# A change to a kernel

A Trainium2 kernel in Tile. Each change is traced through the code before it is run; then its result is given, and at the end why.

## The kernel

This version passes the check below. Parts that the changes do not touch are left out, as marked.

~~~python
from contextlib import ExitStack
import concourse.bass as bass
import concourse.tile as tile
from concourse import mybir
from concourse._compat import with_exitstack
from concourse.masks import make_identity
F32 = mybir.dt.float32
BF16 = mybir.dt.bfloat16
I32 = mybir.dt.int32
AF = mybir.ActivationFunctionType
OP = mybir.AluOpType
AX = mybir.AxisListType
PE = mybir.EngineType.PE
P = 128
N = 3125
D = 128
E = 53125
NB = (N + P - 1) // P
NP = NB * P
TAIL = N - (NB - 1) * P
BANK = 512
BPB = BANK // P
NCH = (NB + BPB - 1) // BPB
EP = 125
EC = E // EP
NT = (E + NB * (P - 1)) // P
NT = (NT + 7) // 8 * 8
REC = 4
GRP = 8
RB = 2 * BANK
EPS = 1e-5
W = 16
TE = (E + P - 1) // P
# ... lines 34 to 40 stand in the diff
PADDST = 4095
@with_exitstack
def any_order(ctx: ExitStack, tc: tile.TileContext, a: dict, out: bass.AP):
    nc = tc.nc
    R8 = a["L1_gnn_W"].shape[0]
    R16, NBASE = a["L2_gnn_comp"].shape
    NL = a["L0_gnn_W1"].shape[0]
    DE = a["edge_attr_32"].shape[1]
    const = ctx.enter_context(tc.tile_pool(name="const", bufs=1))
    dram = ctx.enter_context(tc.tile_pool(name="dram", bufs=1, space=bass.MemoryType.DRAM))
    psum = ctx.enter_context(tc.tile_pool(name="psum", bufs=1, space=bass.MemoryType.PSUM))
    PS = psum.tile([P, NCH, BANK], F32, name="PS")
    acc = PS.rearrange("p k c -> p (k c)")
    aux = psum.tile([P, BANK], F32, name="aux")
    slots = dram.tile([P * NT, REC], F32, name="slots")
    xtab = [dram.tile([NP, D], F32, name=f"xtab{l}") for l in range(NL)]
# ... lines 57 to 59 left out
    ident = const.tile([P, P], F32, name="ident")
    make_identity(nc, ident)
    iota_row = const.tile([P, P], F32, name="iota_row")
    nc.gpsimd.iota(iota_row, pattern=[[1, P]], base=0, channel_multiplier=0,
                   allow_small_or_imprecise_dtypes=True)
    iota_p = const.tile([P, 1], F32, name="iota_p")
    nc.gpsimd.iota(iota_p, pattern=[[0, 1]], base=0, channel_multiplier=1,
                   allow_small_or_imprecise_dtypes=True)
    zeros = const.tile([P, BANK], F32, name="zeros")
    nc.vector.memset(zeros, 0.0)
    ones = const.tile([P, P], F32, name="ones")
    nc.vector.memset(ones, 1.0)
    eps = const.tile([P, 1], F32, name="eps")
    nc.vector.memset(eps, EPS)
    x_sb = const.tile([P, NB, D], F32, name="x_sb")
    xT = const.tile([P, NP], F32, name="xT")
    dl = const.tile([P, NT], F32, name="dl")
    srcI = const.tile([P, NT], I32, name="srcI")
# ... lines 78 to 84 left out
    def load(name, shape, src):
        t = const.tile(shape, src.dtype, name=name)
        nc.scalar.dma_start(t, src)
        return t
    def row(ap, n):
        return bass.AP(tensor=ap.tensor, offset=ap.offset, ap=[[0, P], [1, n]])
    with tc.tile_pool(name="bins", bufs=1) as bp:
        raw = {}
        for n_, eng in (("dst", nc.sync), ("src", nc.scalar), ("edge_type_8", nc.sync), ("edge_type_16", nc.scalar)):
            raw[n_] = bp.tile([EP, EC], I32, name=f"raw_{n_}")
# ... lines 95 to 105 left out
        nc.vector.tensor_scalar(blkI, raw["dst"], 7, None, op0=OP.arith_shift_right)
        blk = bp.tile([EP, EC], F32, name="blk")
        nc.vector.tensor_copy(blk, blkI)
        dstf = bp.tile([EP, EC], F32, name="dstf")
        nc.vector.tensor_copy(dstf, raw["dst"])
        nc.vector.tensor_copy(meta[:, :, 0], raw["src"])
        nc.vector.scalar_tensor_tensor(meta[:, :, 1], blk, -float(P), dstf, op0=OP.mult, op1=OP.add)
        nc.vector.tensor_copy(meta[:, :, 2], raw["edge_type_8"])
        nc.vector.tensor_copy(meta[:, :, 3], raw["edge_type_16"])
# ... lines 115 to 122 left out
        before = bp.tile([P, P], F32, name="before")
        nc.vector.tensor_scalar(before, iota_row, iota_p, None, op0=OP.is_gt)
# ... lines 125 to 134 left out
        base = bp.tile([P, NB], F32, name="base")
# ... lines 136 to 148 left out
        nc.vector.scalar_tensor_tensor(rowI, posI, float(NT), tileI, op0=OP.mult, op1=OP.add)
# ... lines 150 to 156 left out
        nc.gpsimd.iota(iota_t, pattern=[[1, NT]], base=0, channel_multiplier=0,
                       allow_small_or_imprecise_dtypes=True)
# ... lines 159 to 164 left out
        W1 = load("W1", [P, NL, D], a["L0_gnn_W1"].rearrange("l i o -> i l o"))
        W2 = load("W2", [P, NL, D], a["L0_gnn_W2"].rearrange("l i o -> i l o"))
        with nc.allow_non_contiguous_dma(reason="a few columns"):
            b1 = load("b1", [P, NL], a["L0_gnn_b1"].rearrange("l o -> o l"))
            compT = load("compT", [NBASE, R16], a["L2_gnn_comp"].rearrange("r b -> b r"))
        b2 = load("b2", [P, NL * D], row(a["L0_gnn_b2"], NL * D))
        rW = load("rW", [P, R8, D], a["L1_gnn_W"].rearrange("r i o -> i r o"))
        root = load("root", [P, D], a["L1_gnn_root"])
# ... lines 173 to 184 left out
        gloop = load("gloop", [P, D], a["L3_gnn_loop_weight"])
# ... lines 186 to 198 left out
    gat = ctx.enter_context(tc.tile_pool(name="gat", bufs=8))
    ohp = ctx.enter_context(tc.tile_pool(name="ohp", bufs=6))
    big = ctx.enter_context(tc.tile_pool(name="big", bufs=1))
    wk = ctx.enter_context(tc.tile_pool(name="wk", bufs=2))
    bases = ctx.enter_context(tc.tile_pool(name="bases", bufs=1))
    def blocks(j):
        b0 = j * BPB
        return b0, min(BPB, NB - b0)
# ... lines 207 to 211 left out
        _, v = nc.values_load_multi_w_load_instructions(
            boff[0:1, which, t0:t0 + GRP], engines=[PE], min_val=0, max_val=most,
            skip_runtime_bounds_check_because="a count of at most NB - 1 blocks, times a constant")
        return v
    def gather(dst, table, idx):
        nc.gpsimd.indirect_dma_start(out=dst, out_offset=None, in_=table,
                                     in_offset=bass.IndirectOffsetOnAxis(ap=idx, axis=0))
    def aggregate(table, idx, weight=None, feature_major=False, beside=None):
# ... lines 220 to 223 left out
                xg = gat.tile([P, D], F32, name="xg")
# ... lines 225 to 238 left out
        off = offsets(t0, 1, (NB - 1) * R8)
# ... lines 240 to 243 left out
        off = offsets(t0, 1, (NB - 1) * R8)
# ... lines 245 to 254 left out
        ws = wk.tile([P, GRP, R8], F32, name="ws")
# ... lines 256 to 258 left out
    def layer_norm(r, dst, nb):
        s = wk.tile([P, BPB], F32, name="ln_s")
        nc.vector.tensor_reduce(s[:, :nb], r, AX.X, OP.add)
        nc.vector.tensor_scalar(s[:, :nb], s[:, :nb], 1.0 / D, None, op0=OP.mult)
        nc.vector.tensor_tensor(r, r, s[:, :nb].unsqueeze(2).to_broadcast([P, nb, D]), OP.subtract)
        sq = wk.tile([P, BPB, D], F32, name="ln_sq")
        nc.scalar.activation(sq[:, :nb, :], r, AF.Square)
        v = wk.tile([P, BPB], F32, name="ln_v")
        nc.vector.tensor_reduce(v[:, :nb], sq[:, :nb, :], AX.X, OP.add)
        nc.scalar.activation(v[:, :nb], v[:, :nb], AF.Sqrt, bias=eps, scale=1.0 / D)
        nc.vector.reciprocal(v[:, :nb], v[:, :nb])
        nc.vector.tensor_tensor(dst, r, v[:, :nb].unsqueeze(2).to_broadcast([P, nb, D]), OP.mult)
    def transpose_x(j):
        b0, nb = blocks(j)
        for k in range(nb):
            nc.tensor.transpose(PS[:, j, k * P:(k + 1) * P], x_sb[:, b0 + k, :], ident)
        nc.scalar.copy(xT[:, b0 * P:(b0 + nb) * P], PS[:, j, :nb * P])
    def residual(j):
        b0, nb = blocks(j)
# ... lines 278 to 283 left out
        rows = table.rearrange("(n r) o -> n (r o)", r=w.shape[1])
# ... lines 285 to 291 left out
                to = wk.tile([P, RB], F32, name="to", bufs=2)
# ... lines 293 to 298 left out
    wrel = const.tile([P, R16, D], F32, name="wrel")
    def relation_weights():
        oc = D // 8
        for o0 in range(0, D, oc):
            ws = bases.tile([NBASE, D, oc], F32, name="wsrc")
            nc.sync.dma_start(ws, a["L2_gnn_weight"][:, :, o0:o0 + oc])
            for o in range(oc):
                nc.tensor.matmul(aux[:, o * R16:(o + 1) * R16], ws[:, :, o], compT, start=True, stop=True)
            nc.vector.tensor_copy(wrel[:, :, o0:o0 + oc], aux[:, :oc * R16].rearrange("p (o r) -> p r o", r=R16))
    nc.tensor.matmul(aux[:, :NB * R8], zeros[:, :P], zeros[:, :NB * R8], start=True, stop=False,
                     skip_group_check=True)
    hT = big.tile([P, NP], F32, name="hT")
    yT = big.tile([P, NP], F32, name="yT")
    cur = x_sb
    for l in range(NL):
# ... lines 314 to 316 left out
        aggregate(a["x"] if l == 0 else xtab[l - 1][:, :], srcI, feature_major=True,
                  beside=(count, means, None)[min(l, 2)])
# ... lines 319 to 325 left out
        new = big.tile([P, NB, D], F32, name="xl", bufs=2)
# ... lines 327 to 343 left out
        cur = new
# ... lines 345 to 351 left out
        b0, nb = blocks(j)
# ... lines 353 to 360 left out
    for n_, idx in (("xs", esrc), ("xd", edst)):
# ... lines 362 to 375 left out
    nc.scalar.activation(alpha, alpha, AF.Sigmoid, bias=ab2[:R16, :])
    nc.tensor.matmul(aux[:, :R16], alpha.to_broadcast([R16, P]), ident[:R16, :R16], start=True, stop=True)
    nc.vector.tensor_tensor(wrel, wrel, aux[:, :R16].unsqueeze(2).to_broadcast([P, R16, D]), OP.mult)
    u_sb = big.tile([P, NP], F32, name="hT")
    for j in range(NCH):
        b0, nb = blocks(j)
# ... lines 382 to 390 left out
        b0, nb = blocks(j)
# ... lines 392 to 399 left out
    def gated(to, ps):
        nc.vector.tensor_tensor(to, ps, gbias, OP.add)
        pr = wk.tile([P, RB], F32, name="pr", bufs=1)
# ... lines 403 to 409 left out
    relation_table(gW, g8, gated)
    for b in range(NB):
        nc.tensor.matmul(acc[:, b * P:(b + 1) * P], xT[:, b * P:(b + 1) * P], gloop, start=b % BPB == 0, stop=False,
                         skip_group_check=True)
    aggregate(g8[:, :], t8I)
    for j in range(NCH):
        b0, nb = blocks(j)
        r = residual(j)
        y = wk.tile([P, BPB, D], F32, name="y", bufs=2)
        layer_norm(r[:, :nb], y[:, :nb], nb)
        full = min(nb, NB - 1 - b0)
        if full:
            nc.sync.dma_start(out[b0 * P:(b0 + full) * P, :].rearrange("(b p) d -> p b d", p=P), y[:, :full])
# ... lines 423 to 428 stand in the diff
    R16, NBASE = a["L2_gnn_comp"].shape
# ... lines 430 to 461 stand in the diff
    ab1 = load("ab1", [1, D], a["L2_gnn_attn_b1"].rearrange("(a o) -> a o", a=1))
    aw2 = load("aw2", [P, D], row(a["L2_gnn_attn_w2"], D))
    ab2 = load("ab2", [P, 1], row(a["L2_gnn_attn_b2"], 1))
    upd = load("upd", [P, D], a["L2_gnn_update"])
    gW = load("gW", [P, R8, D], a["L3_gnn_W"].rearrange("r i o -> i r o"))
# ... lines 467 to 514 stand in the diff
            skip_runtime_bounds_check_because="offsets are held between zero and the most by the arithmetic that makes them")
        return v
    def gather(dst, table, idx):
        nc.gpsimd.indirect_dma_start(out=dst, out_offset=None, in_=table,
                                     in_offset=bass.IndirectOffsetOnAxis(ap=idx, axis=0))
    def one_hot(n, key, name, bufs=6):
        oh = ohp.tile([P, n], F32, name=name, bufs=bufs)
        nc.vector.tensor_scalar(oh, iota[:, :n], key, None, op0=OP.is_equal)
        return oh
    def last_tile(b):
# ... lines 525 to 608 stand in the diff
        b = 0
        for t in range(TE):
            while nextk < NSB and t == first_tile(nextk * SBB):
                s = big.tile([P, (SBN + 2 * W) * R16], F32, name="sums", bufs=2)
# ... lines 613 to 618 stand in the diff
                of = {k: values(shift[0:1, k, t:t + len(group)], (SBN + W) * nr)
                      for k in range(NSB) if any(first_tile(k * SBB) <= u <= last_tile(min(NB, (k + 1) * SBB) - 1) for u in group)}
                if gated or count:
                    oc = values(offs[0:1, t:t + len(group)], N - 1)
            xg = gat.tile([P, GX], F32, name="xg")
            gather(xg[:, :width], table, srcI[:, t:t + 1])
            if gated:
                rg = wk.tile([P, R8], F32, name="rg", bufs=4)
                nc.vector.scalar_tensor_tensor(rg, iota[:, :R8], et8[:, t:t + 1], xg[:, D:GX],
                                               op0=OP.is_equal, op1=OP.mult)
                g = wk.tile([P, 1], F32, name="g", bufs=4)
                nc.vector.tensor_reduce(g, rg, AX.X, OP.add)
                oh = ohp.tile([P, W * nr], F32, name=f"oh{nr}")
# ... lines 632 to 636 left out
            ps = psum.tile([P, TE], F32, name="pw", bufs=3)
# ... lines 638 to 641 left out
            if gated or count:
                pc = ps[:R8, 2 * P:2 * P + W]
                nc.tensor.matmul(pc, rg, one_hot(W, dlr[:, t:t + 1], "ohw"), start=True, stop=True)
                w = cnt[:, bass.ds(oc[t % GRP], W)]
                nc.vector.tensor_tensor(w, pc, w, OP.add)
            while b < NB and t == last_tile(b):
                k = b // SBB
                at = W + (b - k * SBB) * P
                finish(b, sums[k][:, at * nr:(at + P) * nr].rearrange("p (d r) -> p r d", r=nr))
                b += 1
    def by_relation(b, s, w, nr, first):
        pb = psum.tile([P, D], F32, name="pb", bufs=2)
        first(pb)
        for r in range(nr):
            nc.tensor.matmul(pb, s[:, r, :], w[:, r, :], start=False, stop=r == nr - 1)
        return pb
    def residual(b, pb):
# ... lines 659 to 665 stand in the diff
        ci = wk.tile([R8, P], F32, name="ci")
        nc.vector.tensor_scalar(ci, cnt[:, blk], 1.0, None, op0=OP.max)
        nc.vector.reciprocal(ci, ci)
        pr = psum.tile([P, 2 * BANK], F32, name="pr", bufs=1)
        for r in range(R8):
            nc.tensor.matmul(pr[:, r * P:(r + 1) * P], sel[:, r, :], ci, start=True, stop=True)
# ... lines 672 to 684 stand in the diff
    nc.vector.tensor_copy(eaT, pt[:2 * DE, :R16])
# ... lines 686 to 692 stand in the diff
        nc.vector.tensor_copy(gT, pt[:, :R16])
        ends.append(gT)
    pb = psum.tile([P, D], F32, name="pb", bufs=2)
    nc.tensor.matmul(pb[:R16, :D], ends[0], aw1s, start=True, stop=False)
    nc.tensor.matmul(pb[:R16, :D], ends[1], aw1d, start=False, stop=False)
    nc.tensor.matmul(pb[:R16, :D], eaT, aw1e, start=False, stop=False)
    nc.tensor.matmul(pb[:R16, :D], ones[0:1, :R16], ab1, start=False, stop=True)
    eh = const.tile([R16, D], F32, name="f_eh")
    nc.vector.scalar_tensor_tensor(eh, pb[:R16, :D], 0.0, aw2[:R16, :], op0=OP.max, op1=OP.mult)
    alpha = const.tile([R16, 1], F32, name="f_alpha")
    nc.vector.tensor_reduce(alpha, eh, AX.X, OP.add)
    nc.scalar.activation(alpha, alpha, AF.Sigmoid, bias=ab2[:R16, :])
    pt = psum.tile([P, P], F32, name="pt", bufs=1)
    nc.tensor.matmul(pt[:, :R16], alpha.to_broadcast([R16, P]), ident[:R16, :R16], start=True, stop=True)
    nc.vector.tensor_tensor(wrel, wrel, pt[:, :R16].unsqueeze(2).to_broadcast([P, R16, D]), OP.mult)
    V = const.tile([P, R8], F32, name="f_V")
    gconst = const.tile([P, R8], F32, name="f_gconst")
    for h in range(0, R8, BPB):
        gbias = wk.tile([P, BANK], F32, name="hT", bufs=2)
        nc.scalar.dma_start(gbias, row(a["L3_gnn_bias_term"][h:h + BPB], BANK))
        ggw = wk.tile([P, BANK], F32, name="yT", bufs=2)
        nc.scalar.dma_start(ggw, row(a["L3_gnn_gate_weight"][h:h + BPB], BANK))
        nc.vector.tensor_tensor(gbias, gbias, ggw, OP.mult)
        nc.vector.tensor_reduce(gconst[:, h:h + BPB], gbias.rearrange("p (r o) -> p r o", o=D), AX.X, OP.add)
        nc.vector.tensor_tensor(ggw, gW[:, h:h + BPB, :].rearrange("p r o -> p (r o)"), ggw, OP.mult)
        nc.vector.tensor_reduce(V[:, h:h + BPB], ggw.rearrange("p (r o) -> p r o", o=D), AX.X, OP.add)
    nc.vector.tensor_add(gconst, gconst, ggb)
    def finish2(b, s):
        blk = slice(b * P, (b + 1) * P)
# ... lines 722 to 748 stand in the diff
@with_exitstack
# ... lines 750 to 781 stand in the diff
            lasts = bass.AP(tensor=e.tensor, offset=e.offset + P - 1, ap=[[1, 1], [P, FULL]])
# ... lines 783 to 792 stand in the diff
        nc.vector.tensor_sub(span, hi, lo)
        nc.vector.tensor_scalar(bad[:, 1, :], span, float(W - 1), None, op0=OP.is_gt)
        nc.vector.tensor_scalar(bad[:, 2, :FULL], span[:, :FULL], 1.0, None, op0=OP.is_lt)
        drift = tmp.tile([1, TE], F32, name="drift")
        nc.gpsimd.iota(drift, pattern=[[1, TE]], base=0, channel_multiplier=0,
                       allow_small_or_imprecise_dtypes=True)
# ... lines 799 to 804 stand in the diff
        nc.vector.tensor_reduce(found, inner, AX.XY, OP.add)
        rows = tmp.tile([1, 1], F32, name="rows")
        nc.vector.tensor_reduce(rows, bad, AX.XY, OP.add)
# ... lines 808 to 817 stand in the diff
        any_order(tc, a, out)
_INS = ['x', 'src', 'dst', 'edge_attr_32', 'edge_attr_32_n2', 'edge_type_16', 'edge_type_8',
        'L0_gnn_W1', 'L0_gnn_b1', 'L0_gnn_W2', 'L0_gnn_b2', 'L1_gnn_W', 'L1_gnn_root', 'L1_gnn_bias',
        'L2_gnn_weight', 'L2_gnn_comp', 'L2_gnn_attn_w1', 'L2_gnn_attn_b1', 'L2_gnn_attn_w2', 'L2_gnn_attn_b2',
        'L2_gnn_update', 'L3_gnn_W', 'L3_gnn_bias_term', 'L3_gnn_gate_weight', 'L3_gnn_gate_bias',
        'L3_gnn_loop_weight']
def kernel(**inputs):
    import numpy as _np
    import concourse.bacc as _bacc
# ... lines 827 to 838 left out
~~~

## The check

Each version is built for the chip and then run in the instruction-level simulator with its race detector on. The run must end, and the outputs must be finite and agree with the reference within bounds. A version can fail by a data race, a semaphore race, a deadlock, NaN or inf, wrong values, a read of memory that it has not written, or a refusal by the build. The simulator fills memory that was never written with NaN and refuses most reads of bytes that still belong to an earlier tile. Tile gives a tile its slot at its first write; tiles of one tag take their slots in the order in which the code first writes them, while other ready work may be reordered; a deadlock over slots is found when the kernel is built. The race detector takes semaphore waits and drains, with what follows from them, as order. Queue order serves between TensorE's matmuls and transposes, except in the row-tile case below; on another engine it does not order a compute instruction's write after an earlier compute instruction's read, whatever the distance. It also counts as data races, when nothing orders them, two engines on one PSUM bank and 32-partition quadrant, reads included; two matmuls from different row tiles of one tiling mode into one bank and quadrant; and two Pool instructions in which different Q7 cores both read or both write the same 16 partitions, the cores being counted from each operand's start partition. A wait on an engine's compute instruction covers its earlier compute instructions. Most reads of SBUF or PSUM bytes last written under another tensor's name are refused, padding included.

## Change 1, to the kernel above

~~~diff
--- before.py
+++ after.py
@@ -34,7 +34,11 @@
 FULL = TE - 1
 LASTN = E - FULL * P
 QR = TE // 4
-SBB = 3
+F16 = mybir.dt.float16
+WK = W + 1
+NK = NB * WK
+GIN_A = 2048
+SBB = 4
 NSB = (NB + SBB - 1) // SBB
 SBN = SBB * P
 DRIFT = 44.0
@@ -423,6 +427,198 @@
         if full < nb:
             nc.sync.dma_start(out[(NB - 1) * P:, :], y[:TAIL, full])
 @with_exitstack
+def gin_layers(ctx: ExitStack, tc: tile.TileContext, a: dict, pre: dict, outer: ExitStack, eps, srcI, xtab):
+    nc = tc.nc
+    NL = a["L0_gnn_W1"].shape[0]
+    ident, keys, lo, hi = (pre[k] for k in ("ident", "keys", "lo", "hi"))
+    dram = ctx.enter_context(tc.tile_pool(name="g_dram", bufs=1, space=bass.MemoryType.DRAM))
+    psum = ctx.enter_context(tc.tile_pool(name="g_psum", bufs=1, space=bass.MemoryType.PSUM))
+    big = ctx.enter_context(tc.tile_pool(name="g_big", bufs=1, side="right"))
+    wk = ctx.enter_context(tc.tile_pool(name="g_wk", bufs=1, side="right"))
+    xsd = [dram.tile([NP, 3, D], BF16, name=f"xsd{l}") for l in range(NL - 1)]
+    sup = [(0, GIN_A), (GIN_A, N)]
+    AT = [big.tile([P, NB, c1 - c0 + 2 * W], BF16, name=f"AT{k}") for k, (c0, c1) in enumerate(sup)]
+    xs = [big.tile([P, BPB if j < NCH - 1 else NB - BPB * (NCH - 1), 3, D], BF16, name=f"xs{j}") for j in range(NCH)]
+    nc.vector.memset(xs[NCH - 1], 0.0)
+    b1 = wk.tile([P, NL], F32, name="b1")
+    with nc.allow_non_contiguous_dma(reason="a few columns"):
+        nc.scalar.dma_start(b1, a["L0_gnn_b1"].rearrange("l o -> o l"))
+    def cols(j):
+        c0 = j * BANK
+        c1 = min(N, c0 + BANK)
+        k = 0 if c0 < GIN_A else 1
+        return c0, c1 - c0, k, c0 - sup[k][0] + W
+    def last_tile(c1):
+        return min(TE - 1, int((c1 + DRIFT) * E / (N * P)))
+    def first_tile(c0):
+        return max(0, int((c0 - DRIFT - W) * E / (N * P)))
+    def values(rowap, engine, most):
+        _, v = nc.values_load_multi_w_load_instructions(
+            rowap, engines=[engine], min_val=0, max_val=most,
+            skip_runtime_bounds_check_because="offsets are held between zero and the most by the arithmetic that makes them")
+        return v
+    def split(xn, to, nb, rows=P):
+        for i in range(3):
+            if i < 2:
+                nc.scalar.copy(to[:rows, :nb, i, :], xn[:rows, :nb, :])
+                nc.vector.tensor_tensor(xn[:rows, :nb, :], xn[:rows, :nb, :], to[:rows, :nb, i, :], OP.subtract)
+            else:
+                nc.vector.tensor_copy(to[:rows, :nb, i, :], xn[:rows, :nb, :])
+    def blocks(j):
+        b0 = j * BPB
+        return b0, min(BPB, NB - b0)
+    def first_parts(j):
+        b0, nb = blocks(j)
+        xn = wk.tile([P, BPB, D], F32, name="xn")
+        rows = P if b0 + nb < NB else TAIL
+        nc.sync.dma_start(xn[:rows, :nb, :], a["x"][b0 * P:b0 * P + (nb - 1) * P + rows, :].rearrange(
+            "(b p) d -> p b d", p=rows))
+        split(xn, xs[j], nb, rows)
+    def add_self(k):
+        c0, c1 = sup[k]
+        for b in range(c0 // P, (c1 + P - 1) // P):
+            m = min(P, N - b * P)
+            o = AT[k][:, b, b * P - c0 + W:b * P - c0 + W + m]
+            nc.vector.tensor_tensor(o, o, identh[:, :m], OP.add)
+    W1, W2, b2 = {}, {}, {}
+    def weights(l):
+        W1[l] = wk.tile([P, D], F32, name="W1", bufs=2)
+        nc.scalar.dma_start(W1[l], a["L0_gnn_W1"][l])
+        W2[l] = wk.tile([P, D], F32, name="W2", bufs=2)
+        nc.scalar.dma_start(W2[l], a["L0_gnn_W2"][l])
+        b2[l] = wk.tile([P, D], F32, name="b2", bufs=2)
+        ap = a["L0_gnn_b2"][l]
+        nc.scalar.dma_start(b2[l], bass.AP(tensor=ap.tensor, offset=ap.offset, ap=[[0, P], [1, D]]))
+    def dense(l, j, sp_pool, finish):
+        c0, n, k, at = cols(j)
+        b0, nb = blocks(j)
+        acc = psum.tile([P, BANK], F32, name="acc", bufs=2)
+        for s in range(NB):
+            for i in range(3):
+                nc.tensor.matmul(acc[:, :n], xs[s // BPB][:, s % BPB, i, :], AT[k][:, s, at:at + n],
+                                 start=s == 0 and i == 0, stop=s == NB - 1 and i == 2)
+        hT = wk.tile([P, BANK], F32, name="hT")
+        nc.vector.tensor_copy(hT[:, :n], acc[:, :n])
+        pr = psum.tile([P, 2, BANK], F32, name="pr", bufs=1)
+        nc.tensor.matmul(pr[:, 0, :n], W1[l], hT[:, :n], start=True, stop=True)
+        yT = wk.tile([P, BANK], F32, name="yT")
+        nc.scalar.activation(yT[:, :n], pr[:, 0, :n], AF.Relu, bias=b1[:, l:l + 1])
+        rows = P if nb > 1 else n
+        for q in range(nb):
+            nc.tensor.matmul(pr[:rows, 1, q * P:(q + 1) * P], yT[:, q * P:q * P + rows], W2[l], start=True, stop=True)
+        xn = wk.tile([P, BPB, D], F32, name="xn")
+        nc.vector.tensor_tensor(xn[:rows, :nb, :], pr[:rows, 1, :nb * D].rearrange("p (q d) -> p q d", d=D),
+                                b2[l][:rows].unsqueeze(1).to_broadcast([rows, nb, D]), OP.add)
+        finish(l, j, xn, rows, nb)
+    sp_ctx = ExitStack()
+    sp_pool = sp_ctx.enter_context(tc.tile_pool(name="g_parts", bufs=1, side="right"))
+    def keep(l, j, xn, rows, nb):
+        b0 = j * BPB
+        sp = sp_pool.tile([P, BPB, 3, D], BF16, name="sp")
+        split(xn, sp, nb, rows)
+        nc.sync.dma_start(xsd[l][b0 * P:b0 * P + (nb - 1) * P + rows].rearrange("(b p) i d -> p b i d", p=rows),
+                          sp[:rows, :nb])
+    def back(l):
+        for j in range(NCH):
+            b0, nb = blocks(j)
+            rows = P if b0 + nb < NB else TAIL
+            (nc.sync, nc.scalar)[j % 2].dma_start(xs[j][:rows, :nb], xsd[l][b0 * P:b0 * P + (nb - 1) * P + rows].rearrange(
+                "(b p) i d -> p b i d", p=rows))
+    weights(0)
+    with tc.tile_pool(name="g_build", bufs=1) as bp, tc.tile_pool(name="g_hot", bufs=4) as hots:
+        places = bp.tile([P, 2, TE], F32, name="places")
+        nc.sync.dma_start(places, keys[:, :2, :])
+        srcmod, keyb = places[:, 0, :], places[:, 1, :]
+        nc.scalar.dma_start(srcI, pre["srcs"][:, :])
+        iotah = bp.tile([P, NK], F16, name="iotah")
+        nc.gpsimd.iota(iotah, pattern=[[1, NK]], base=0, channel_multiplier=0, allow_small_or_imprecise_dtypes=True)
+        identh = bp.tile([P, P], BF16, name="identh")
+        nc.vector.tensor_copy(identh, ident)
+        regs = bp.tile([65, TE], I32, name="regs")
+        row = bp.tile([1, TE], F32, name="row")
+        for k, (c0, c1) in enumerate(sup):
+            nc.vector.tensor_scalar(row, lo, float(W - c0), 0.0, op0=OP.add, op1=OP.max)
+            nc.vector.tensor_scalar(regs[32 * k:32 * k + 1, :], row, float(c1 - c0 + W), None, op0=OP.min)
+        offs = [regs[32 * k:32 * k + 1, :] for k in range(2)]
+        sto = regs[64:65, :]
+        nc.vector.memset(row, 0.0)
+        nc.vector.tensor_sub(row[:, 1:], hi[:, :FULL], lo[:, :FULL])
+        nc.vector.tensor_scalar(row[:, 1:], row[:, 1:], -float(W), None, op0=OP.add)
+        same = bp.tile([1, TE], F32, name="same")
+        nc.vector.memset(same, 0.0)
+        nc.vector.tensor_tensor(same[:, 1:], lo[:, 1:], hi[:, :FULL], OP.is_equal)
+        nc.vector.tensor_tensor(row, row, same, OP.mult)
+        nc.vector.tensor_scalar(sto, row, float(W), None, op0=OP.add)
+        old = None
+        done = 0
+        for t in range(TE):
+            if t % GRP == 0:
+                n = min(GRP, TE - t)
+                og = {k: values(offs[k][:, t:t + n], mybir.EngineType.Activation, c1 - c0 + W)
+                      for k, (c0, c1) in enumerate(sup)
+                      if any(first_tile(c0) <= u <= last_tile(c1) for u in range(t, t + n))}
+                sg = values(sto[:, t:t + n], PE, W)
+            if t % 24 == 12 and t // 24 < NCH:
+                first_parts(t // 24)
+            ohs = hots.tile([P, P], BF16, name="ohs")
+            nc.vector.tensor_scalar(ohs, iotah[:, :P], srcmod[:, t:t + 1], None, op0=OP.is_equal)
+            ohk = hots.tile([P, NK], BF16, name="ohk", bufs=3)
+            nc.vector.tensor_scalar(ohk, iotah, keyb[:, t:t + 1], None, op0=OP.is_equal)
+            ps = psum.tile([P, NK], F32, name="pa", bufs=3)
+            nc.tensor.matmul(ps, ohs, ohk, start=True, stop=t == 0)
+            ps3 = ps.rearrange("p (s w) -> p s w", w=WK)
+            if t > 0:
+                nc.tensor.matmul(ps3[:, :, 0:1], old[0], old[1].rearrange("p (s w) -> p s w", w=WK)[:, :, bass.ds(sg[t % GRP], 1)],
+                                 start=False, stop=True)
+            old = (ohs, ohk)
+            for k, (c0, c1) in enumerate(sup):
+                if first_tile(c0) <= t <= last_tile(c1):
+                    nc.scalar.copy(AT[k][:, :, bass.ds(og[k][t % GRP], W)], ps3[:, :, :W])
+            if done == 0 and t == last_tile(GIN_A):
+                add_self(0)
+                for j in range(NCH):
+                    if cols(j)[2] == 0:
+                        dense(0, j, sp_pool, keep)
+                        done += 1
+        add_self(1)
+    for j in range(done, NCH):
+        dense(0, j, sp_pool, keep)
+    for l in range(1, NL - 1):
+        weights(l)
+        back(l - 1)
+        for j in range(NCH):
+            dense(l, j, sp_pool, keep)
+    sp_ctx.close()
+    l = NL - 1
+    weights(l)
+    back(l - 1)
+    x_pool = outer.enter_context(tc.tile_pool(name="f_x", bufs=1))
+    x_sb = x_pool.tile([P, NB, D], F32, name="x_sb")
+    nc.vector.memset(x_sb[:, NB - 1, :], 0.0)
+    nc.sync.dma_start(x_sb[:, :NB - 1, :], a["x"][:(NB - 1) * P, :].rearrange("(b p) d -> p b d", p=P))
+    nc.sync.dma_start(x_sb[:TAIL, NB - 1, :], a["x"][(NB - 1) * P:, :])
+    def norm(l, j, xn, rows, nb):
+        b0 = j * BPB
+        o = x_sb[:rows, b0:b0 + nb, :]
+        nc.vector.tensor_tensor(xn[:rows, :nb, :], xn[:rows, :nb, :], o, OP.add)
+        layer_norm(nc, wk, eps, xn[:rows, :nb, :], o, rows, nb)
+        nc.sync.dma_start(xtab[b0 * P:b0 * P + (nb - 1) * P + rows, :].rearrange("(b p) d -> p b d", p=rows), o)
+    for j in range(NCH):
+        dense(l, j, None, norm)
+    return x_sb
+def layer_norm(nc, wk, eps, r, dst, rows, nb):
+    s = wk.tile([P, BPB], F32, name="ln_s", bufs=2)[:rows, :nb]
+    nc.vector.tensor_reduce(s, r, AX.X, OP.add)
+    nc.vector.tensor_scalar(s, s, 1.0 / D, None, op0=OP.mult)
+    nc.vector.tensor_tensor(r, r, s.unsqueeze(2).to_broadcast([rows, nb, D]), OP.subtract)
+    v = wk.tile([P, BPB], F32, name="ln_v", bufs=2)[:rows, :nb]
+    for k in range(nb):
+        sq = wk.tile([P, D], F32, name="ln_sq", bufs=2)
+        nc.scalar.activation(sq[:rows], r[:, k, :], AF.Square, accum_out=v[:, k:k + 1])
+    nc.scalar.activation(v, v, AF.Sqrt, bias=eps[:rows], scale=1.0 / D)
+    nc.vector.reciprocal(v, v)
+    nc.vector.tensor_tensor(dst, r, v.unsqueeze(2).to_broadcast([rows, nb, D]), OP.mult)
+@with_exitstack
 def in_order(ctx: ExitStack, tc: tile.TileContext, a: dict, out: bass.AP, pre: dict):
     nc = tc.nc
     R8 = a["L1_gnn_W"].shape[0]
@@ -430,32 +626,37 @@
     NL = a["L0_gnn_W1"].shape[0]
     DE = a["edge_attr_32"].shape[1]
     GX = D + R8
-    const = ctx.enter_context(tc.tile_pool(name="f_const", bufs=1))
+    ident, iota, ones, keys, lo = (pre[k] for k in ("ident", "iota", "ones", "keys", "lo"))
     dram = ctx.enter_context(tc.tile_pool(name="f_dram", bufs=1, space=bass.MemoryType.DRAM))
+    xtab = [dram.tile([NP, D], F32, name=f"fx{l}") for l in range(2)]
+    gtab = dram.tile([NP, GX], F32, name="gtab")
+    own = ctx.enter_context(tc.tile_pool(name="f_own", bufs=1))
+    eps = own.tile([P, 1], F32, name="f_eps")
+    nc.vector.memset(eps, EPS)
+    srcI = own.tile([P, TE], I32, name="f_srcI")
+    x_sb = gin_layers(tc, a, pre, ctx, eps, srcI, xtab[0])
+    const = ctx.enter_context(tc.tile_pool(name="f_const", bufs=1, side="right"))
     psum = ctx.enter_context(tc.tile_pool(name="f_psum", bufs=1, space=bass.MemoryType.PSUM))
-    wk = ctx.enter_context(tc.tile_pool(name="f_wk", bufs=3))
-    gat = ctx.enter_context(tc.tile_pool(name="f_gat", bufs=24))
-    ohp = ctx.enter_context(tc.tile_pool(name="f_ohp", bufs=6))
-    xtab = [dram.tile([NP, D], F32, name=f"fx{l}") for l in range(NL + 1)]
-    gtab = dram.tile([NP, GX], F32, name="gtab")
-    ident, iota, ones = pre["ident"], pre["iota"], pre["ones"]
-    eps = const.tile([P, 1], F32, name="f_eps")
-    nc.vector.memset(eps, EPS)
+    wk = ctx.enter_context(tc.tile_pool(name="f_wk", bufs=3, side="right"))
+    gat = ctx.enter_context(tc.tile_pool(name="f_gat", bufs=24, side="right"))
+    ohp = ctx.enter_context(tc.tile_pool(name="f_ohp", bufs=6, side="right"))
+    big = ctx.enter_context(tc.tile_pool(name="f_sums", bufs=1, side="right"))
+    edges = const.tile([P, 4, TE], F32, name="edges")
+    nc.sync.dma_start(edges, keys[:, 2:, :])
+    dlr, key8, key16, et8 = (edges[:, i, :] for i in range(4))
+    offs = const.tile([1, TE], I32, name="f_offs")
+    nc.vector.tensor_copy(offs, lo)
+    shift = const.tile([1, NSB, TE], I32, name="f_shift")
     def load(name, shape, src):
         t = const.tile(shape, src.dtype, name="f_" + name)
         nc.scalar.dma_start(t, src)
         return t
     def row(ap, n):
         return bass.AP(tensor=ap.tensor, offset=ap.offset, ap=[[0, P], [1, n]])
-    W1 = load("W1", [P, NL, D], a["L0_gnn_W1"].rearrange("l i o -> i l o"))
-    W2 = load("W2", [P, NL, D], a["L0_gnn_W2"].rearrange("l i o -> i l o"))
-    with nc.allow_non_contiguous_dma(reason="a few columns"):
-        b1 = load("b1", [P, NL], a["L0_gnn_b1"].rearrange("l o -> o l"))
-        compT = load("compT", [NBASE, R16], a["L2_gnn_comp"].rearrange("r b -> b r"))
-    b2 = load("b2", [P, NL * D], row(a["L0_gnn_b2"], NL * D))
     rW = load("rW", [P, R8, D], a["L1_gnn_W"].rearrange("r i o -> i r o"))
     root = load("root", [P, D], a["L1_gnn_root"])
     rbias = load("rbias", [1, D], a["L1_gnn_bias"].rearrange("(a o) -> a o", a=1))
+    comp = load("comp", [P, R16 * NBASE], row(a["L2_gnn_comp"], R16 * NBASE))
     aw1s = load("aw1s", [P, D], a["L2_gnn_attn_w1"][0:D, :])
     aw1d = load("aw1d", [P, D], a["L2_gnn_attn_w1"][D:2 * D, :])
     aw1e = load("aw1e", [2 * DE, D], a["L2_gnn_attn_w1"][2 * D:2 * D + 2 * DE, :])
@@ -467,48 +668,22 @@
     gb8 = load("gb8", [R8, D], a["L3_gnn_bias_term"])
     ggb = load("ggb", [P, R8], row(a["L3_gnn_gate_bias"], R8))
     gloop = load("gloop", [P, D], a["L3_gnn_loop_weight"])
+    bases = load("bases", [P, NBASE, D], a["L2_gnn_weight"].rearrange("b i o -> i b o"))
     esrc = load("esrc", [R16, 1], a["src"][0:R16].rearrange("(p o) -> p o", o=1))
     edst = load("edst", [R16, 1], a["dst"][0:R16].rearrange("(p o) -> p o", o=1))
     ea = const.tile([R16, 2 * DE], F32, name="f_ea")
     nc.scalar.dma_start(ea[:, :DE], a["edge_attr_32"][0:R16, :])
     nc.scalar.dma_start(ea[:, DE:], a["edge_attr_32_n2"][0:R16, :])
-    x_sb = const.tile([P, NB, D], F32, name="f_x")
-    nc.vector.memset(x_sb[:, NB - 1, :], 0.0)
-    nc.sync.dma_start(x_sb[:, :NB - 1, :], a["x"][:(NB - 1) * P, :].rearrange("(b p) d -> p b d", p=P))
-    nc.sync.dma_start(x_sb[:TAIL, NB - 1, :], a["x"][(NB - 1) * P:, :])
-    xT = const.tile([P, NP], F32, name="f_xT")
+    sel = const.tile([R8, R8, P], F32, name="f_sel")
+    nc.vector.tensor_copy(sel, ident[:R8, :R8].unsqueeze(2).to_broadcast([R8, R8, P]))
     cnt = const.tile([R8, NP + W], F32, name="f_cnt")
     gts = const.tile([P, NB, R8], F32, name="f_gts")
-    srcI = const.tile([P, TE], I32, name="f_srcI")
-    dlr = const.tile([P, TE], F32, name="f_dlr")
-    key8 = const.tile([P, TE], F32, name="f_key8")
-    key16 = const.tile([P, TE], F32, name="f_key16")
-    et8 = const.tile([P, TE], F32, name="f_et8")
-    offs = const.tile([1, TE], I32, name="f_offs")
-    shift = const.tile([1, NSB, TE], I32, name="f_shift")
-    with tc.tile_pool(name="f_pre", bufs=1) as pp:
-        f, lo = pre["f"], pre["lo"]
-        rel = pp.tile([QR, 4, P], F32, name="rel")
-        nc.vector.tensor_tensor(rel, f["dst"], f["dst"][:, :, 0:1].to_broadcast([QR, 4, P]), OP.subtract)
-        k8 = pp.tile([QR, 4, P], F32, name="k8")
-        nc.vector.scalar_tensor_tensor(k8, rel, float(R8), f["edge_type_8"], op0=OP.mult, op1=OP.add)
-        k16 = pp.tile([QR, 4, P], F32, name="k16")
-        nc.vector.scalar_tensor_tensor(k16, rel, float(R16), f["edge_type_16"], op0=OP.mult, op1=OP.add)
-        for n, (rows, dst) in enumerate(((f["src"], srcI), (rel, dlr), (k8, key8), (k16, key16),
-                                         (f["edge_type_8"], et8))):
-            ps = psum.tile([P, TE], F32, name="pw", bufs=3)
-            for k in range(4):
-                nc.tensor.transpose(ps[:, k * QR:(k + 1) * QR], rows[:, k, :], ident[:QR, :QR])
-            (nc.vector.tensor_copy if n % 2 == 0 else nc.scalar.copy)(dst, ps)
-        nc.vector.tensor_copy(offs, lo)
+    wrel = const.tile([P, R16, D], F32, name="f_wrel")
     def shifts(nr):
         for k in range(NSB):
             sh = wk.tile([1, TE], F32, name="sh", bufs=2)
-            nc.vector.tensor_scalar(sh, pre["lo"], float(W - k * SBN), 0.0, op0=OP.add, op1=OP.max)
+            nc.vector.tensor_scalar(sh, lo, float(W - k * SBN), 0.0, op0=OP.add, op1=OP.max)
             nc.vector.tensor_scalar(shift[:, k, :], sh, float(SBN + W), float(nr), op0=OP.min, op1=OP.mult)
-    def blocks(j):
-        b0 = j * BPB
-        return b0, min(BPB, NB - b0)
     def values(rowap, most):
         _, v = nc.values_load_multi_w_load_instructions(
             rowap, engines=[mybir.EngineType.DVE], min_val=0, max_val=most,
@@ -525,84 +700,22 @@
         return min(TE - 1, int((128.0 * (b + 1) + DRIFT) * E / (N * P)))
     def first_tile(b):
         return max(0, int((128.0 * b - DRIFT - W) * E / (N * P)))
-    def layer_norm(r, dst, nb):
-        s = wk.tile([P, BPB], F32, name="ln_s")
-        nc.vector.tensor_reduce(s[:, :nb], r, AX.X, OP.add)
-        nc.vector.tensor_scalar(s[:, :nb], s[:, :nb], 1.0 / D, None, op0=OP.mult)
-        nc.vector.tensor_tensor(r, r, s[:, :nb].unsqueeze(2).to_broadcast([P, nb, D]), OP.subtract)
-        v = wk.tile([P, BPB], F32, name="ln_v")
-        for k in range(nb):
-            sq = wk.tile([P, D], F32, name="ln_sq")
-            nc.scalar.activation(sq, r[:, k, :], AF.Square, accum_out=v[:, k:k + 1])
-        nc.scalar.activation(v[:, :nb], v[:, :nb], AF.Sqrt, bias=eps, scale=1.0 / D)
-        nc.vector.reciprocal(v[:, :nb], v[:, :nb])
-        nc.vector.tensor_tensor(dst, r, v[:, :nb].unsqueeze(2).to_broadcast([P, nb, D]), OP.mult)
-    def transpose_x(b):
+    def norm(r, b):
+        layer_norm(nc, wk, eps, r, x_sb[:, b:b + 1, :], P, 1)
+    def xT(b):
         pt = psum.tile([P, P], F32, name="pt", bufs=1)
         nc.tensor.transpose(pt, x_sb[:, b, :], ident)
-        nc.scalar.copy(xT[:, b * P:(b + 1) * P], pt)
-    wrel = const.tile([P, R16, D], F32, name="f_wrel")
-    def relation_weights():
-        oc = D // 4
-        with tc.tile_pool(name="bases", bufs=1) as bases:
-            for o0 in range(0, D, oc):
-                ws = bases.tile([NBASE, D, oc], F32, name="wsrc")
-                nc.sync.dma_start(ws, a["L2_gnn_weight"][:, :, o0:o0 + oc])
-                pr = psum.tile([P, 2 * BANK], F32, name="pr", bufs=1)
-                for o in range(oc):
-                    nc.tensor.matmul(pr[:, o * R16:(o + 1) * R16], ws[:, :, o], compT, start=True, stop=True)
-                nc.vector.tensor_copy(wrel[:, :, o0:o0 + oc], pr[:, :oc * R16].rearrange("p (o r) -> p r o", r=R16))
-    relation_weights()
-    big_ctx = ExitStack()
-    big = big_ctx.enter_context(tc.tile_pool(name="f_gin", bufs=1))
-    for l in range(NL):
-        acc = big.tile([P, NP + W], F32, name="acc")
-        nc.vector.memset(acc, 0.0)
-        table = a["x"] if l == 0 else xtab[l - 1][:, :]
-        cur = x_sb if l == 0 else prev
-        nxt = big.tile([P, NB, D], F32, name="xl", bufs=2)
-        j = 0
-        for t in range(TE):
-            if t % GRP == 0:
-                off = values(offs[0:1, t:t + GRP], N - 1)
-            xg = gat.tile([P, GX], F32, name="xg")
-            gather(xg[:, :D], table, srcI[:, t:t + 1])
-            ps = psum.tile([P, TE], F32, name="pw", bufs=3)
-            nc.tensor.matmul(ps[:, :W], xg[:, :D], one_hot(W, dlr[:, t:t + 1], "ohw"), start=True, stop=True)
-            w = acc[:, bass.ds(off[t % GRP], W)]
-            nc.vector.tensor_tensor(w, ps[:, :W], w, OP.add)
-            while j < NCH and t == last_tile(min(NB, (j + 1) * BPB) - 1):
-                b0, nb = blocks(j)
-                c = slice(b0 * P, (b0 + nb) * P)
-                n = nb * P
-                pr = psum.tile([P, 2 * BANK], F32, name="pr", bufs=1)
-                for k in range(nb):
-                    nc.tensor.transpose(pr[:, k * P:(k + 1) * P], cur[:, b0 + k, :], ident)
-                hT = wk.tile([P, BANK], F32, name="hT", bufs=2)
-                nc.vector.tensor_tensor(hT[:, :n], pr[:, :n], acc[:, c], OP.add)
-                nc.tensor.matmul(pr[:, BANK:BANK + n], W1[:, l, :], hT[:, :n], start=True, stop=True)
-                yT = wk.tile([P, BANK], F32, name="yT", bufs=2)
-                nc.scalar.activation(yT[:, :n], pr[:, BANK:BANK + n], AF.Relu, bias=b1[:, l:l + 1])
-                for k in range(nb):
-                    nc.tensor.matmul(pr[:, k * P:(k + 1) * P], yT[:, k * P:(k + 1) * P], W2[:, l, :],
-                                     start=True, stop=True)
-                nc.vector.tensor_tensor(nxt[:, b0:b0 + nb, :], pr[:, :n].rearrange("p (k d) -> p k d", d=D),
-                                        b2[:, l * D:(l + 1) * D].unsqueeze(1).to_broadcast([P, nb, D]), OP.add)
-                if l == NL - 1:
-                    nc.vector.tensor_add(nxt[:, b0:b0 + nb, :], nxt[:, b0:b0 + nb, :], x_sb[:, b0:b0 + nb, :])
-                    layer_norm(nxt[:, b0:b0 + nb, :], x_sb[:, b0:b0 + nb, :], nb)
-                    for k in range(nb):
-                        transpose_x(b0 + k)
-                    nc.sync.dma_start(xtab[l].rearrange("(b p) d -> p b d", p=P)[:, b0:b0 + nb, :],
-                                      x_sb[:, b0:b0 + nb, :])
-                else:
-                    nc.sync.dma_start(xtab[l].rearrange("(b p) d -> p b d", p=P)[:, b0:b0 + nb, :],
-                                      nxt[:, b0:b0 + nb, :])
-                j += 1
-        prev = nxt
-    big_ctx.close()
-    big = ctx.enter_context(tc.tile_pool(name="f_sums", bufs=1))
-    def relational(table, width, nr, key, finish, gated=False, count=False):
+        t = wk.tile([P, P], F32, name="xT", bufs=2)
+        nc.scalar.copy(t, pt)
+        return t
+    def relation_weights(r):
+        for b in range(NBASE):
+            c = comp[:, r * NBASE + b:r * NBASE + b + 1]
+            if b == 0:
+                nc.vector.tensor_scalar(wrel[:, r, :], bases[:, b, :], c, None, op0=OP.mult)
+            else:
+                nc.vector.scalar_tensor_tensor(wrel[:, r, :], bases[:, b, :], c, wrel[:, r, :], op0=OP.mult, op1=OP.add)
+    def relational(table, width, nr, key, finish, gated=False, count=False, beside=None):
         shifts(nr)
         sums = {}
         nextk = 0
@@ -613,6 +726,8 @@
                 nc.vector.memset(s[:, :(SBN + 2 * W) * nr], 0.0)
                 sums[nextk] = s
                 nextk += 1
+            if beside is not None:
+                beside(t)
             mine = [k for k in range(NSB) if first_tile(k * SBB) <= t <= last_tile(min(NB, (k + 1) * SBB) - 1)]
             if t % GRP == 0:
                 group = range(t, min(t + GRP, TE))
@@ -659,7 +774,6 @@
         r = wk.tile([P, 1, D], F32, name="res", bufs=4)
         nc.vector.scalar_tensor_tensor(r[:, 0, :], pb, 0.0, x_sb[:, b, :], op0=OP.max, op1=OP.add)
         return r
-    sel = pre["sel"]
     nc.vector.memset(cnt, 0.0)
     def finish1(b, s):
         blk = slice(b * P, (b + 1) * P)
@@ -672,13 +786,13 @@
         sc = wk.tile([P, R8, P], F32, name="sc", bufs=1)
         nc.vector.tensor_tensor(sc, s, pr.rearrange("p (r d) -> p r d", d=P), OP.mult)
         def first(pb):
-            nc.tensor.matmul(pb, xT[:, blk], root, start=True, stop=False)
+            nc.tensor.matmul(pb, xT(b), root, start=True, stop=False)
             nc.tensor.matmul(pb, ones[0:1, :], rbias, start=False, stop=False)
         r = residual(b, by_relation(b, sc, rW, R8, first))
-        layer_norm(r, x_sb[:, b:b + 1, :], 1)
-        transpose_x(b)
-        nc.sync.dma_start(xtab[NL][b * P:(b + 1) * P, :], x_sb[:, b, :])
-    relational(xtab[NL - 1][:, :], D, R8, key8, finish1, count=True)
+        norm(r, b)
+        nc.sync.dma_start(xtab[1][b * P:(b + 1) * P, :], x_sb[:, b, :])
+    relational(xtab[0][:, :], D, R8, key8, finish1, count=True,
+               beside=lambda t: relation_weights(t // 16 - 4) if t % 16 == 0 and 0 <= t // 16 - 4 < R16 else None)
     eaT = const.tile([2 * DE, R16], F32, name="f_eaT")
     pt = psum.tile([P, P], F32, name="pt", bufs=1)
     nc.tensor.transpose(pt[:2 * DE, :R16], ea, ident[:R16, :R16])
@@ -686,7 +800,7 @@
     ends = []
     for n_, idx in (("xs", esrc), ("xd", edst)):
         g = const.tile([R16, D], F32, name="f_" + n_)
-        gather(g, xtab[NL][:, :], idx)
+        gather(g, xtab[1][:, :], idx)
         gT = const.tile([P, R16], F32, name="f_" + n_ + "T")
         pt = psum.tile([P, P], F32, name="pt", bufs=1)
         nc.tensor.transpose(pt[:, :R16], g, ident[:R16, :R16])
@@ -722,27 +836,27 @@
         pd = psum.tile([P, P], F32, name="pt", bufs=1)
         nc.tensor.matmul(pd, ones[:R8, :], cnt[:, blk], start=True, stop=True)
         xd = wk.tile([P, P], F32, name="xd", bufs=2)
-        nc.vector.tensor_tensor(xd, xT[:, blk], pd, OP.mult)
+        nc.vector.tensor_tensor(xd, xT(b), pd, OP.mult)
         r = residual(b, by_relation(b, s, wrel, R16, lambda pb: nc.tensor.matmul(pb, xd, upd, start=True, stop=False)))
-        layer_norm(r, x_sb[:, b:b + 1, :], 1)
-        transpose_x(b)
+        norm(r, b)
+        xt = xT(b)
         pg = psum.tile([P, P], F32, name="pt", bufs=1)
-        nc.tensor.matmul(pg[:, :R8], xT[:, blk], V, start=True, stop=True)
+        nc.tensor.matmul(pg[:, :R8], xt, V, start=True, stop=True)
         nc.vector.tensor_tensor(gts[:, b, :], pg[:, :R8], gconst, OP.add)
         nc.scalar.activation(gts[:, b, :], gts[:, b, :], AF.Sigmoid)
         rows = gtab[b * P:(b + 1) * P, :]
         nc.sync.dma_start(rows[:, :D], x_sb[:, b, :])
         nc.sync.dma_start(rows[:, D:GX], gts[:, b, :])
-    relational(xtab[NL][:, :], D, R16, key16, finish2)
+    relational(xtab[1][:, :], D, R16, key16, finish2)
     nc.vector.memset(cnt, 0.0)
     def finish3(b, s):
         blk = slice(b * P, (b + 1) * P)
         def first(pb):
-            nc.tensor.matmul(pb, xT[:, blk], gloop, start=True, stop=False)
+            nc.tensor.matmul(pb, xT(b), gloop, start=True, stop=False)
             nc.tensor.matmul(pb, cnt[:, blk], gb8, start=False, stop=False)
         r = residual(b, by_relation(b, s, gW, R8, first))
         y = wk.tile([P, 1, D], F32, name="y", bufs=2)
-        layer_norm(r, y, 1)
+        layer_norm(nc, wk, eps, r, y, P, 1)
         m = min(P, N - b * P)
         nc.sync.dma_start(out[b * P:b * P + m, :], y[:m, 0, :])
     relational(gtab[:, :], GX, R8, key8, finish3, gated=True)
@@ -750,32 +864,29 @@
 def gnn_kernel(ctx: ExitStack, tc: tile.TileContext, a: dict, out: bass.AP):
     nc = tc.nc
     pp = ctx.enter_context(tc.tile_pool(name="pre", bufs=1))
+    dram = ctx.enter_context(tc.tile_pool(name="pre_dram", bufs=1, space=bass.MemoryType.DRAM))
     R8 = a["L1_gnn_W"].shape[0]
-    keep = pp
-    lo = keep.tile([1, TE], F32, name="lo")
-    f = {}
+    R16 = a["L2_gnn_comp"].shape[0]
+    keys = dram.tile([P, 6, TE], F32, name="keys")
+    srcs = dram.tile([P, TE], I32, name="srcs")
+    lo = pp.tile([1, TE], F32, name="lo")
+    hi = pp.tile([1, TE], F32, name="hi")
+    flag = pp.tile([1, 1], I32, name="flag")
+    ident = pp.tile([P, P], F32, name="p_ident")
+    iota = pp.tile([P, 2 * P], F32, name="p_iota")
+    ones = pp.tile([P, P], F32, name="p_ones")
     with (tc.tile_pool(name="pre_psum", bufs=1, space=bass.MemoryType.PSUM) as psum,
           tc.tile_pool(name="pre_tmp", bufs=1) as tmp):
-        ident = pp.tile([P, P], F32, name="p_ident")
-        make_identity(nc, ident)
-        iota = pp.tile([P, 2 * P], F32, name="p_iota")
-        nc.gpsimd.iota(iota, pattern=[[1, 2 * P]], base=0, channel_multiplier=0,
-                       allow_small_or_imprecise_dtypes=True)
-        ones = pp.tile([P, P], F32, name="p_ones")
-        nc.vector.memset(ones, 1.0)
-        sel = pp.tile([R8, R8, P], F32, name="p_sel")
-        nc.vector.tensor_copy(sel, ident[:R8, :R8].unsqueeze(2).to_broadcast([R8, R8, P]))
-        lohi = tmp.tile([1, 2, TE], I32, name="lohi")
+        raw = {}
         for n, (name, pad) in enumerate((("dst", PADDST), ("src", 0), ("edge_type_8", 0), ("edge_type_16", 0))):
             eng = (nc.sync, nc.scalar)[n % 2]
-            r = tmp.tile([QR, 4, P], I32, name="raw_" + name)
+            r = raw[name] = tmp.tile([QR, 4, P], I32, name="raw_" + name)
             nc.vector.memset(r[96:QR, 3, :], pad)
             e = a[name]
             eng.dma_start(r[:, :3, :], e[:3 * QR * P].rearrange("(k q p) -> q k p", q=QR, p=P))
             eng.dma_start(r[:QR - 1, 3, :], e[3 * QR * P:FULL * P].rearrange("(q p) -> q p", p=P))
             eng.dma_start(r[QR - 1:QR, 3, :LASTN], e[FULL * P:].rearrange("(q p) -> q p", q=1))
-            f[name] = keep.tile([QR, 4, P], F32, name="f_" + name)
-            nc.vector.tensor_copy(f[name], r)
+        lohi = tmp.tile([1, 2, TE], I32, name="lohi")
         e = a["dst"]
         with nc.allow_non_contiguous_dma(reason="the tiles' first and last destinations"):
             firsts = bass.AP(tensor=e.tensor, offset=e.offset, ap=[[1, 1], [P, TE]])
@@ -783,10 +894,17 @@
             nc.sync.dma_start(lohi[:, 0, :], firsts)
             nc.scalar.dma_start(lohi[:, 1, :FULL], lasts)
             nc.scalar.dma_start(lohi[:, 1, FULL:], e[E - 1:E].rearrange("(a o) -> a o", a=1))
-        hi = tmp.tile([1, TE], F32, name="hi")
+        make_identity(nc, ident)
+        nc.gpsimd.iota(iota, pattern=[[1, 2 * P]], base=0, channel_multiplier=0,
+                       allow_small_or_imprecise_dtypes=True)
+        nc.vector.memset(ones, 1.0)
+        f = {}
+        for name in raw:
+            f[name] = tmp.tile([QR, 4, P], F32, name="f_" + name)
+            nc.vector.tensor_copy(f[name], raw[name])
         nc.vector.tensor_copy(lo, lohi[:, 0, :])
         nc.vector.tensor_copy(hi, lohi[:, 1, :])
-        bad = tmp.tile([1, 5, TE], F32, name="bad")
+        bad = tmp.tile([1, 8, TE], F32, name="bad")
         nc.vector.memset(bad, 0.0)
         nc.vector.tensor_tensor(bad[:, 0, :FULL], hi[:, :FULL], lo[:, 1:], OP.is_gt)
         span = tmp.tile([1, TE], F32, name="span")
@@ -799,6 +917,11 @@
         nc.vector.scalar_tensor_tensor(drift, drift, -float(N * P) / E, lo, op0=OP.mult, op1=OP.add)
         nc.vector.tensor_scalar(bad[:, 3, :], drift, DRIFT, None, op0=OP.is_gt)
         nc.vector.tensor_scalar(bad[:, 4, :], drift, -DRIFT, None, op0=OP.is_lt)
+        step = tmp.tile([1, TE], F32, name="step")
+        nc.vector.tensor_sub(step[:, :FULL], lo[:, 1:], lo[:, :FULL])
+        nc.vector.tensor_scalar(bad[:, 5, :FULL], step[:, :FULL], float(W), None, op0=OP.is_gt)
+        nc.vector.tensor_scalar(bad[:, 6, :1], lo[:, :1], 0.0, None, op0=OP.is_gt)
+        nc.vector.tensor_scalar(bad[:, 7, :1], lo[:, FULL:], float(N - W), None, op0=OP.is_lt)
         inner = tmp.tile([QR, 4, P - 1], F32, name="inner")
         nc.vector.tensor_tensor(inner, f["dst"][:, :, :P - 1], f["dst"][:, :, 1:], OP.is_gt)
         found = tmp.tile([QR, 1], F32, name="found")
@@ -808,10 +931,35 @@
         ps = psum.tile([1, 1], F32, name="ps_found")
         nc.tensor.matmul(ps, ones[:QR, 0:1], found, start=True, stop=False)
         nc.tensor.matmul(ps, ones[0:1, 0:1], rows, start=False, stop=True)
-        flag = keep.tile([1, 1], I32, name="flag")
         nc.vector.tensor_scalar(flag, ps, 0.0, None, op0=OP.is_equal)
+        rel = tmp.tile([QR, 4, P], F32, name="rel")
+        nc.vector.tensor_tensor(rel, f["dst"], f["dst"][:, :, 0:1].to_broadcast([QR, 4, P]), OP.subtract)
+        sbI = tmp.tile([QR, 4, P], I32, name="sbI")
+        nc.vector.tensor_scalar(sbI, raw["src"], 7, None, op0=OP.arith_shift_right)
+        sb = tmp.tile([QR, 4, P], F32, name="sb")
+        nc.vector.tensor_copy(sb, sbI)
+        mod = tmp.tile([QR, 4, P], F32, name="mod")
+        nc.vector.scalar_tensor_tensor(mod, sb, -float(P), f["src"], op0=OP.mult, op1=OP.add)
+        kb = tmp.tile([QR, 4, P], F32, name="kb")
+        nc.vector.scalar_tensor_tensor(kb, sb, float(WK), rel, op0=OP.mult, op1=OP.add)
+        k8 = tmp.tile([QR, 4, P], F32, name="k8")
+        nc.vector.scalar_tensor_tensor(k8, rel, float(R8), f["edge_type_8"], op0=OP.mult, op1=OP.add)
+        k16 = tmp.tile([QR, 4, P], F32, name="k16")
+        nc.vector.scalar_tensor_tensor(k16, rel, float(R16), f["edge_type_16"], op0=OP.mult, op1=OP.add)
+        turned = tmp.tile([P, 6, TE], F32, name="turned")
+        turnedI = tmp.tile([P, TE], I32, name="turnedI")
+        for n, r in enumerate((mod, kb, f["src"], rel, k8, k16, f["edge_type_8"])):
+            pt = psum.tile([P, TE], F32, name="pt", bufs=4)
+            for k in range(4):
+                nc.tensor.transpose(pt[:, k * QR:(k + 1) * QR], r[:, k, :], ident[:QR, :QR])
+            (nc.vector.tensor_copy if n % 2 == 0 else nc.scalar.copy)(
+                turnedI if n == 2 else turned[:, n - (n > 2), :], pt)
+            if n == 1:
+                nc.sync.dma_start(keys[:, :2, :], turned[:, :2, :])
+        nc.sync.dma_start(srcs[:, :], turnedI)
+        nc.scalar.dma_start(keys[:, 2:, :], turned[:, 2:, :])
     good = nc.values_load(flag[0:1, 0:1], min_val=0, max_val=1)
-    pre = {"ident": ident, "iota": iota, "ones": ones, "sel": sel, "f": f, "lo": lo}
+    pre = {"ident": ident, "iota": iota, "ones": ones, "keys": keys, "srcs": srcs, "lo": lo, "hi": hi}
     with tc.If(good > 0) as cmp:
         in_order(tc, a, out, pre)
     with cmp.Else():
~~~

### Trace

1. The hunks, in the diff's order.
 - Constants: adds F16, WK = 17, NK = 425, GIN_A = 2048; SBB goes 3 to 4, so NSB = 7 and SBN = 512.
 - `gin_layers`: new. Pools g_big, g_wk and g_parts on the right, g_build and g_hot on the left; PSUM tags acc(2), pr(1), pa(3); DRAM `xsd`; dense adjacency tiles `AT`, bf16 parts `xs`.
 - `layer_norm`: now a function taking `wk`, `eps`, `rows`.
 - `in_order` setup: pools move right, `edges` comes from DRAM `keys`; `xT` stops being a tile and becomes a function that uses PSUM tag "pt".
 - `relation_weights(r)`: vector arithmetic on `comp` and `bases`, run through `beside`.
 - `finish1`, `finish2`, `finish3`: call `xT(b)` in place of a slice of the old tile.
 - `gnn_kernel`: writes `keys` and `srcs`, three more order tests, seven transposed tables.

2. SBUF at its fullest (GIN layer 0 inside g_build), in bytes per partition rounded to 32. g_big: AT0 25*2080*2 = 104000, AT1 25*1109*2 = 55450 -> 55456, xs 19200; 178656. g_wk: b1 32, xn 2048, W1, W2 and b2 1024 each, hT 2048, yT 2048, ln_s and ln_v 64 each, ln_sq 1024; 10400. g_parts 3072. pre: lo and hi 3328, flag 32, ident 512, iota 1024, ones 512; 5408. f_own 1696. g_build: 3328 + 864 + 256 + 3*1664 = 9440. g_hot: 4*256 + 3*864 = 3616. The total is 212288. The Trainium skill's SBUF page gives about 208 KiB usable, which is 212992. A few hundred bytes remain, so it fits by this count, narrowly.

3. Does pool nesting hold? On the left, f_own is followed by g_build and g_hot, which close before f_x opens through `outer`. On the right, g_parts is the newest and `sp_ctx.close()` removes it first; g_wk and g_big go at the return, before f_const opens. Each side is a stack; closed.

4. PSUM banks. In `gin_layers`, acc 2, pr 2 banks, pa 3 (425 fp32 = 1700 B, one bank): 7 of 8. In `in_order`, pw 3, pb 2, pr 2, pt 1: 8 of 8. In `pre_psum`, pt 4 plus ps_found 1. All fit.

5. Are all columns of AT that `dense` reads written? Tile t writes W = 16 columns at `lo + W - c0`, clamped. Column 0 needs lo[0] = 0 (test 6), gaps need steps of at most 16 (test 5), the end needs lo[415] >= 3109 (test 7). For AT0 `dense` reads 16 to 2063; the last tile is int(2092*53125/400000) = 277, where drift 44 keeps lo past 2048. For AT1 the first tile is int((2048-60)*0.1328) = 264, at or before the one that covers 2048. The unwritten margins are never read; closed.

6. The carry column. `ps3[:, :, 0:1]` accumulates the previous tile's one-hot at column `sg`. With no shared destination sto = 16, the column that no edge key reaches, since a span of at most 15 gives rel 0 to 15; it is zero. With a shared destination sto = hi - lo of the previous tile. The first matmul starts with `start=True` over all 425 columns, so the second adds to written columns. At t = 0 only one matmul runs, with stop. Closed.

7. `xs` readiness. `first_parts(j)` runs at t = 12, 36, ..., 156, before the first `dense` at t = 277. xs[6] is memset, then 53 rows are filled. `dense` for j = 6 has n = 53, rows = 53, nb = 1. `back(l)` reads `xsd` rows that `keep` wrote, exactly the first 3125. Closed.

8. Operands. `regs` rows start at partitions 0, 32 and 64, quadrant starts. One-hot fp16 input with an fp32 pointer scalar is allowed by the Trainium skill's VectorE page on scalar operands. ScalarE reads PSUM and writes bf16 to SBUF; fine. `relation_weights` runs at t = 64, 80, ..., 304, r = 0 to 15, before alpha scales wrel.

9. The new `xT(b)`: `pt = psum.tile([P, P], F32, name="pt", bufs=1)`, a transpose into it, then `nc.scalar.copy(t, pt)`. Each call takes the only "pt" slot. Which callers hold a "pt" tile at that moment?
 - `finish1`: `first(pb)` holds pb, another tag; `pr` is another tag too. Clear.
 - `finish3`: `xT(b)` is evaluated before its matmul is issued; only pb is open. Clear.
 - `finish2`, second use: `xt = xT(b)` ends with its copy, then `pg` takes "pt". Clear.
 - `finish2`, first use: `pd = psum.tile([P, P], F32, name="pt", bufs=1)`, then a matmul into pd, then `nc.vector.tensor_tensor(xd, xT(b), pd, OP.mult)`. Here pd is open.

10. Run step 9's last case for b = 0. pd is first written by its matmul and holds slot 0 of "pt". Python evaluates the argument `xT(b)` next, so the transpose into a second "pt" tile is traced before the `tensor_tensor`. That transpose is the new tile's first write and needs slot 0. Slot 0 is free only after every accessor of pd, and the `tensor_tensor` is one. The `tensor_tensor` reads `t`, which the copy writes from the second tile, which waits for the transpose. The chain closes on itself: transpose -> release of pd -> multiply -> copy -> transpose.

11. Could the scheduler escape by giving the second tile the slot first? Tiles of one tag are first written in code order, and pd's matmul comes first. Could pd and pt be separate tags because the Python variables differ? Then pd and pg would each add a bank to the 8 of step 4, ten in all, and the earlier kernel, with the same pt, pd and pg and tags pw, pb and pr, would not have fitted. The explicit name is therefore the shared tag. The removed line read a slice of the SBUF tile `xT`, so no second "pt" was needed while pd was live.

12. Remaining places. DRAM `keys` and `srcs` are tiles written before the branch; gather rows are below 3125 and were written by `norm`. The sums tag with bufs=2 asks for block group 2 at t = 128 while group 0 ends at t = 73; no cycle there.

13. Ranking. The slot cycle in `finish2` holds on every schedule and is met while the kernel is built, whatever branch the data would take. The narrow space total of step 2 is the only rival, and it fits by the count. The forecast is a deadlock over the single "pt" slot.

Verdict before the run: it deadlocks (chance of passing: 3 in 100).

### Result

The version deadlocked.

~~~text
DeadlockException: Deadlock detected!
Tile pt_18245 (needed by I-18246, InstMatmult from kernel.py::707) is waiting for a slot of tag 'pt' (without tag= or offset=, a tile's tag is its name) of pool 'f_psum' (bufs=1); all of that tag's slots are held by pt_18242.
Tile pw_18340 (needed by I-18341, InstMatmult from kernel.py::753) is waiting for a slot of tag 'pw' (without tag= or offset=, a tile's tag is its name) of pool 'f_psum' (bufs=3); all of that tag's slots are held by pw_18296, pw_18322, pw_18331.
Tile xg_18649 (needed by I-18652, InstDMACopy from kernel.py::693) is waiting for a slot of tag 'xg' (without tag= or offset=, a tile's tag is its name) of pool 'f_gat' (bufs=24); all of that tag's slots are held by xg_18334, xg_18343, xg_18352, xg_18361, xg_18370, xg_18379, xg_18405, xg_18414, xg_18423, xg_18432, xg_18441, xg_18450, xg_18459, xg_18468, xg_18542, xg_18551, xg_18560, xg_18569, xg_18578, xg_18587, xg_18596, xg_18605, xg_18631, xg_18640.
Tile oh16_18409 (needed by I-18410, InstTensorScalarPtr from kernel.py::697) is waiting for a slot of tag 'oh16' (without tag= or offset=, a tile's tag is its name) of pool 'f_ohp' (bufs=6); all of that tag's slots are held by oh16_18338, oh16_18347, oh16_18356, oh16_18365, oh16_18374, oh16_18383.
Tile sums_19811 (needed by I-19812, InstMemset from kernel.py::726) is waiting for a slot of tag 'sums' (without tag= or offset=, a tile's tag is its name) of pool 'f_sums' (bufs=2); all of that tag's slots are held by sums_17982, sums_18821.
Tile ohw_24336 (needed by I-24337, InstTensorScalarPtr from kernel.py::697) is waiting for a slot of tag 'ohw' (without tag= or offset=, a tile's tag is its name) of pool 'f_ohp' (bufs=6); all of that tag's slots are held by ohw_24234, ohw_24251, ohw_24268, ohw_24285, ohw_24302, ohw_24319.
If the tiles on a line above must be live at the same time, raise bufs= for their tag or give some of them another tag.
  line 983, in kernel: with tile.TileContext(nc) as tc:
~~~

## Trying a fix

Steps 9 and 10 found it: pt_18245, needed by matmul I-18246 at line 707, is the transpose's tile inside `xT(b)`, and pt_18242, which holds the one 'pt' slot, is `pd`. The transpose must be traced before `pd` is written.

~~~diff
--- before.py
+++ after.py
@@ -834,8 +834,9 @@
     def finish2(b, s):
         blk = slice(b * P, (b + 1) * P)
+        xt = xT(b)
         pd = psum.tile([P, P], F32, name="pt", bufs=1)
         nc.tensor.matmul(pd, ones[:R8, :], cnt[:, blk], start=True, stop=True)
         xd = wk.tile([P, P], F32, name="xd", bufs=2)
-        nc.vector.tensor_tensor(xd, xT(b), pd, OP.mult)
+        nc.vector.tensor_tensor(xd, xt, pd, OP.mult)
         r = residual(b, by_relation(b, s, wrel, R16, lambda pb: nc.tensor.matmul(pb, xd, upd, start=True, stop=False)))
         norm(r, b)
~~~

The transpose and its copy into SBUF now precede `pd`, so the single 'pt' slot is free when the matmul into `pd` needs it, and the multiply waits for no further 'pt' tile. No tile, bank or byte is added, and the two 'xT' slots in `wk` still serve both calls. The lines 'pw', 'xg', 'oh16', 'sums' and 'ohw' should clear with it. A fault that the failed build hid, in the new GIN layers, remains the risk. Chance of passing: 88 in 100.

The patched version passed the check.

The run confirms that the reordered call passes the check; it did not run the patched version on a chip. The patch cures the fault for the check, keeps the whole change and its single 'pt' slot, and gives up nothing of it. The printed `finish1` and `finish3` need no mending. "must be traced before `pd` is written" is too strong: copying `pd` to SBUF before the call would also free the slot.

## Why change 1 failed

The slot of a `bufs=1` tag returns only after the last access to its tile. An instruction that reads or writes such a tile must therefore not depend on a later tile of the same tag. The rule comes from how Tile hands out slots, at first writes in code order. Before the change this operand was `xT[:, blk]`, a slice of an SBUF tile, so no second "pt" tile was wanted while `pd` was live.

On a chip. The build stops while the instructions are being ordered, so no program exists and nothing reaches a chip.

The trace in hindsight. Steps 9 to 11 decided it, and they hold. Step 5 has false words: of tile 277 it says that "drift 44 keeps lo past 2048", but 277 * 400000 / 53125 - 44 is 2041.6, and the bound passes 2048 only at tile 278, with 2049.2. The columns are still covered.

Step 12 closed the gather by its indices. It did not note that `norm` leaves rows 3125 to 3199 of `xtab[0]` unwritten while the table operand spans all NP rows. The patched version keeps that operand and passed, so the check does not refuse it. The step names `norm` as the writer of the gathered rows, which holds for `xtab[0]` alone: the rows of `xtab[1]` and `gtab` are written by the DMAs in `finish1` and `finish2`.

The patch changes no pool, so the pass also shows that the pools fit, as step 2 forecast with its narrow total of 212288 bytes.

To carry over. When a stored tile becomes a helper that takes a slot of a `bufs=1` tag, check at each call, including calls inside an argument list, whether a tile of that tag is already written and still to be read or written by an instruction that depends on the helper's result.
